# A change to a kernel

A Trainium2 kernel in raw Bass. Each change is traced through the code before it is run; then its result is given, and at the end why.

## The inputs

From the reference program:

~~~python
kernel_name = 'mk_gnn_ffn_d1_gnn_r8_c554b6'
~~~

The reference program's inputs, by name, type and shape:

~~~text
x: float32 [1250, 768]
src: int32 [20000]
dst: int32 [20000]
L0_gnn_Wsrc: float32 [2, 768, 768]
L0_gnn_bsrc: float32 [2, 768]
L0_gnn_Wdst: float32 [2, 768, 768]
L0_gnn_bdst: float32 [2, 768]
L0_gnn_attn: float32 [2, 8, 96]
L0_gnn_ln_w: float32 [2, 768]
L0_gnn_ln_b: float32 [2, 768]
L0_gnn_on_w: float32 [768]
L0_gnn_on_b: float32 [768]
L0_ffn_ln1_w: float32 [768]
L0_ffn_ln1_b: float32 [768]
L0_ffn_ln2_w: float32 [768]
L0_ffn_ln2_b: float32 [768]
L0_ffn_attn_qkv_w: float32 [768, 2304]
L0_ffn_attn_qkv_b: float32 [2304]
L0_ffn_attn_proj_w: float32 [768, 768]
L0_ffn_attn_proj_b: float32 [768]
L0_ffn_w_g: float32 [768, 8]
L0_ffn_exp_fc_w: float32 [8, 768, 3072]
L0_ffn_exp_fc_b: float32 [8, 1, 3072]
L0_ffn_exp_proj_w: float32 [8, 3072, 768]
L0_ffn_exp_proj_b: float32 [8, 1, 768]
~~~

## The kernel

This version passes the check below. Parts that the changes do not touch are left out, as marked.

~~~python
from contextlib import ExitStack
import concourse.bass as bass
from concourse import mybir
ALU = mybir.AluOpType
ACT = mybir.ActivationFunctionType
AX = mybir.AxisListType
F32 = mybir.dt.float32
F32R = mybir.dt.float32r
BF16 = mybir.dt.bfloat16
I32 = mybir.dt.int32
U32 = mybir.dt.uint32
N, D = 1250, 768
P, NT = 125, 10
KC = D // 128
# ... lines 15 to 21 stand in the diff
CH = 16
CE = E // CH
NH, HD = 12, 64
PAIRS = NH // 2
NX, F = 8, 4 * D
CAP = 390
SLOTS = NX * CAP
FG = 12
FJ = F // 128 // FG
ROWS = [(0, 128), (128, 128), (256, 128), (384, 6)]
# ... lines 32 to 36 left out
def past(t, n):
    return not isinstance(t, int) or t >= n
class Chain:
    def __init__(self, eng, sem, base=0):
        self.eng, self.sem, self.base, self.n = eng, sem, base, 0
    def do(self, ins):
        ins.then_inc(self.sem, 1)
        self.n += 1
    def wait(self):
        self.eng.wait_ge(self.sem, self.base + self.n)
# ... lines 47 to 49 left out
def laps(eng, n, body):
    body(0)
    with eng.Fori(1, n) as i:
        body(i)
def build(nc, a, out):
    with ExitStack() as top:
        def sb(name, shape, dt=F32, ctx=top):
            return ctx.enter_context(nc.sbuf_tensor(name, shape, dt))
        def ps(name, shape, ctx, dt=F32):
            return ctx.enter_context(nc.psum_tensor(name, shape, dt))
        live = []
        def sem(name):
            live.append(nc.alloc_semaphore(name=name))
            return live[-1]
# ... lines 64 to 73 left out
        hs_dram = dram("hs_dram", (N, DX))
        hd_dram = dram("hd_dram", (N, DX))
        logit_dram = dram("logit_dram", (GH, ETP * EP))
# ... lines 77 to 89 left out
        lanes = sb("lanes", [128, P], F32, edge)
        src_item = sb("src_item", [128, ITEMS], I32, edge)
        dst_idx = sb("dst_idx", [128, ETP], I32, edge)
        dst_rel = sb("dst_rel", [128, ITEMS], F32, edge)
# ... lines 94 to 98 left out
        def layer_norm(ch, source, dest, temps, w=None, b=None):
# ... lines 100 to 107 left out
            nc.vector.tensor_scalar(rstd[:, :], mv[:, :, 1], LN_EPS, None, ALU.add).then_inc(var_ready, 1)
# ... lines 109 to 124 left out
        def norm_temps(ctx, name):
            return (sb(f"{name}_stats", [P, NT, 12], F32, ctx), sb(f"{name}_mv", [P, NT, 2], F32, ctx),
                    sb(f"{name}_rstd", [P, NT], F32, ctx), sem(f"{name}_var_ready"), sem(f"{name}_std_ready"))
        def turn_pe(pe, source, bank, turned, taken):
            k = 0
            for c in range(KC):
                for t0, n in GROUPS:
                    if k >= len(bank):
                        pe.wait_ge(taken, k - len(bank) + 1)
                    for t in range(n):
                        ins = nc.tensor.transpose(bank[k % len(bank)][:, t * P:t * P + P],
                                                  source[:, t0 + t, c * 128:c * 128 + 128], ident[0:P, 0:P])
                    ins.then_inc(turned, 1)
                    k += 1
        def turn_act(act, dest, bank, turned, taken):
            k = 0
            for c in range(KC):
                for t0, n in GROUPS:
                    act.wait_ge(turned, k + 1)
                    nc.scalar.copy(dest[:, c, t0 * P:(t0 + n) * P], bank[k % len(bank)][:, 0:n * P]).then_inc(taken, 1)
                    k += 1
        TURNS = KC * len(GROUPS)
        with ExitStack() as ctx:
# ... lines 148 to 169 left out
            x_in, src_in, dst_in, dc_in = sem("x_in"), sem("src_in"), sem("dst_in"), sem("dc_in")
            padded, consts, iota_done = sem("padded"), sem("consts"), sem("iota_done")
            v0, src_turned, dst_turned = sem("v0"), sem("src_turned"), sem("dst_turned")
            floats, dst_f_ready, first_ready, below_ready, cut_ready = (
                sem("floats"), sem("dst_f_ready"), sem("first_ready"), sem("below_ready"), sem("cut_ready"))
            pair_ready, pair_out, pair_in, zeroed = sem("pair_ready"), sem("pair_out"), sem("pair_in"), sem("zeroed")
            full = ET - 1 - 128
            with nc.Block() as block:
                @block.sync
                def _(sp):
                    sp.dma_start(x[:, :, :], rows(a["x"])).then_inc(x_in, 16)
                    sp.wait_ge(padded, 2)
                    for name, ra, rb, s in (("src", rows_a, rows_b, src_in), ("dst", drows_a, drows_b, dst_in)):
                        v = a[name]
                        sp.dma_start(ra[:, :], v[0:128 * EP].rearrange("(t e) -> t e", e=EP)).then_inc(s, 16)
                        sp.dma_start(rb[0:full, :], v[128 * EP:(128 + full) * EP].rearrange("(t e) -> t e", e=EP)
                                     ).then_inc(s, 16)
                        sp.dma_start(rb[full:full + 1, 0:E - (ET - 1) * EP],
                                     v[(ET - 1) * EP:E].rearrange("(a e) -> a e", a=1)).then_inc(s, 16)
# ... lines 189 to 194 left out
                    sp.dma_start(pairs8[:, :], pair_dram.rearrange("(h c) k -> h (c k)", h=GH)).then_inc(pair_in, 16)
                @block.scalar
                def _(act):
                    act.wait_ge(consts, 3)
                    act.dma_start(slot_in[0:SLOTS, :].rearrange("(p r) d -> p r d", p=120),
                                  zero[:, :].unsqueeze(1).to_broadcast([120, SLOTS // 120, D])).then_inc(zeroed, 16)
# ... lines 201 to 231 left out
                def _(dve):
# ... lines 233 to 275 left out
                    dve.wait_ge(dc_in, 16 * GH)
# ... lines 277 to 284 left out
                    dve.sem_inc(pair_ready, 1)
# ... lines 286 to 293 left out
        with nc.Fori(0, L) as l:
            with ExitStack() as ctx:
# ... lines 296 to 302 left out
                w_in, b_in, turned, taken = sem("w_in"), sem("b_in"), sem("turned"), sem("taken")
                lin_done, v1 = sem("lin_done"), sem("v1_")
                stored = [sem(f"stored{k}_") for k in range(2)]
                PER = 3
                with nc.Block() as block:
                    @block.sync
                    def _(sp):
# ... lines 310 to 312 left out
                        for k, name in enumerate(("bsrc", "bdst")):
                            sp.dma_start(bias[:, k, :], spread(a[f"L0_gnn_{name}"][bass.ds(l, 1)].rearrange("a d -> (a d)"), P)).then_inc(b_in, 16)
                        sp.dma_start(att[:, :], spread(a["L0_gnn_attn"][bass.ds(l, 1)].rearrange("a h d -> (a h d)"), P)
                                     ).then_inc(b_in, 16)
                        for t in range(NT):
                            for k, table in enumerate((hs_dram, hd_dram)):
                                sp.wait_ge(v1, PER * (2 * t + k + 1) + 1)
                                sp.dma_start(table[t * P:t * P + P, :], rowx[k][:, :]).then_inc(stored[k], 16)
# ... lines 321 to 323 left out
                    def _(pe):
# ... lines 325 to 327 left out
                        for m in range(2 * NT):
# ... lines 329 to 331 left out
                            for half in range(2):
                                for c in range(KC):
                                    ins = nc.tensor.matmul(bank[2 * (m % 4) + half][0:P, 0:384],
                                                           hT[:, c, t * P:t * P + P],
                                                           w[k][:, c, 384 * half:384 * half + 384],
                                                           start=(c == 0), stop=(c == KC - 1))
                            ins.then_inc(lin_done, 1)
# ... lines 339 to 342 left out
                    def _(dve):
                        ch = Chain(dve, v1)
                        dve.wait_ge(b_in, 48)
                        ch.link(nc.vector.tensor_scalar(att[:, :], att[:, :], SLOPE, None, ALU.mult))
                        for m in range(2 * NT):
                            t, k = m // 2, m % 2
                            r = rowx[k]
                            dve.wait_ge(lin_done, m + 1)
                            if t:
                                dve.wait_ge(stored[k], 16 * t)
                            nc.vector.tensor_tensor(r[:, 0:384], bank[2 * (m % 4)][0:P, 0:384], bias[:, k, 0:384],
                                                    ALU.add)
                            ch.link(nc.vector.tensor_tensor(r[:, 384:D], bank[2 * (m % 4) + 1][0:P, 0:384],
                                                            bias[:, k, 384:D], ALU.add))
                            ch.link(nc.vector.tensor_tensor(prod[:, :], r[:, 0:D], att[:, :], ALU.mult))
                            ch.link(nc.vector.tensor_reduce(r[:, D:DX], prod[:, :].rearrange("p (h d) -> p h d", h=GH),
# ... lines 359 to 376 stand in the diff
                picked, handed = sem("picked"), sem("handed")
                got = [sem(f"got{k}_") for k in range(R)]
                z_ready, z_turned, relu_done, l_done, l_taken, l_out = (
                    sem("z_ready"), sem("z_turned"), sem("relu_done"), sem("l_done"),
                    sem("l_taken"), sem("l_out"))
                with nc.Block() as block:
                    @block.sync
                    def _(sp):
                        sp.dma_start(arow[:, :], a["L0_gnn_attn"][bass.ds(l, 1)].rearrange("a h d -> (a h d)")
# ... lines 386 to 395 stand in the diff
                        pool.wait_ge(mask0, 1)
                        nc.gpsimd.affine_select(out=a8[:, :, :], in_=a8[:, :, :], compare_op=ALU.is_ge, fill=0.0, base=0,
                                                pattern=[[128, KC], [-GD, GH]], channel_multiplier=1).then_inc(mask0, 1)
                        pool.wait_ge(mask0, 2)
                        nc.gpsimd.affine_select(out=a8[:, :, :], in_=a8[:, :, :], compare_op=ALU.is_ge, fill=0.0,
# ... lines 401 to 419 stand in the diff
                        dve.wait_ge(a_turned, 1)
                        nc.vector.tensor_copy(acol[:, :], ap_[:, 0:KC]).then_inc(v2, 1)
                        dve.wait_ge(v2, 1)
                        dve.wait_ge(mask0, 3)
# ... lines 424 to 442 stand in the diff
                        nc.tensor.transpose(ap_[:, 0:KC], arow[:, :], ident[0:KC, 0:KC]).then_inc(a_turned, 1)
                        pe.wait_ge(a8_ready, 1)
                        def turn(t, j):
                            pe.wait_ge(z_ready, t + 1)
                            if past(t, 2):
                                pe.wait_ge(relu_done, t - 1)
                            for c in range(KC):
                                ins = nc.tensor.transpose(zt[j % 2][:, c * 128:c * 128 + 128],
                                                          gs[:, j, c * 128:c * 128 + 128], ident[:, :])
# ... lines 452 to 460 stand in the diff
                            nc.tensor.matmul(at, gs[:, j, D:DX], ident[:, :], start=False, stop=True
                                             ).then_inc(l_done, 1)
                        def lap(i):
                            for j in range(R):
                                turn(R * i + j, j)
                                if j:
                                    logits(R * i + j - 1, i, j - 1)
                            logits(R * i + R - 1, i, R - 1)
                        laps(pe, LAPS, lap)
                    @block.scalar
                    def _(act):
                        def lap(i):
                            for j in range(R):
                                t = R * i + j
                                act.wait_ge(z_turned, t + 1)
                                if past(t, 2):
                                    act.wait_ge(l_done, t - 1)
                                nc.scalar.activation(rz[:, j % 2, 0:512], zt[j % 2][:, 0:512], ACT.Relu)
                                nc.scalar.activation(rz[:, j % 2, 512:D], zt[j % 2][:, 512:D], ACT.Relu
                                                     ).then_inc(relu_done, 1)
                        laps(act, LAPS, lap)
                end_stage()
            with ExitStack() as ctx:
# ... lines 484 to 493 left out
                lt_in, v3, ends_ready, ends_out, ends_in, tops_ready, tops_out, tops_in = (
                    sem(n) for n in ("lt_in", "v3_", "ends_ready", "ends_out", "ends_in", "tops_ready",
                                          "tops_out", "tops_in"))
                less_ready, ex_ready, ex_out, blank_ready = (
                    sem("less_ready"), sem("ex_ready"), sem("ex_out"), sem("blank_ready"))
                with nc.Block() as block:
                    @block.sync
                    def _(sp):
                        for g in range(GH):
                            sp.dma_start(lt[g * CH:g * CH + CH, :],
                                         logit_dram[g, 0:E].rearrange("(c e) -> c e", e=CE)).then_inc(lt_in, 16)
# ... lines 505 to 507 left out
                        sp.dma_start(ends8[:, :], pair_dram.rearrange("(h c) k -> h (c k)", h=GH)).then_inc(ends_in, 16)
                        sp.wait_ge(tops_ready, 1)
                        sp.dma_start(top_dram.rearrange("(h c) k -> h (c k)", h=GH), fwd8[:, :]).then_inc(tops_out, 16)
# ... lines 511 to 518 left out
                        sp.wait_ge(ex_out, 16 * (GH + 1))
# ... lines 520 to 524 left out
                    def _(dve):
                        ch = Chain(dve, v3)
                        nc.vector.memset(blank[:, :], 0.0).then_inc(blank_ready, 1)
                        dve.wait_ge(lt_in, 16 * GH)
                        ch.do(nc.vector.tensor_tensor_scan(fwd[:, :], change[:, 0:CE], lt[:, :], -BIG, ALU.add, ALU.max))
                        ch.do(nc.vector.tensor_tensor_scan(bwd[:, ::-1], change[:, CE:0:-1], lt[:, ::-1], -BIG,
                                                           ALU.add, ALU.max))
# ... lines 532 to 536 left out
                        dve.sem_inc(ends_ready, 1)
                        dve.wait_ge(ends_in, 16)
                        ch.do(nc.vector.tensor_tensor_scan(fwd8[:, :], change2[:, 0:2 * CH], ends8[:, :], -BIG,
                                                           ALU.add, ALU.max))
                        ch.do(nc.vector.tensor_tensor_scan(bwd8[:, ::-1], change2[:, 2 * CH:0:-1], ends8[:, ::-1], -BIG,
                                                           ALU.add, ALU.max))
                        ch.wait()
                        nc.vector.tensor_tensor(fwd8[:, :], fwd8[:, :], bwd8[:, :], ALU.max).then_inc(tops_ready, 1)
                        dve.wait_ge(tops_in, 16)
                        for k, e in enumerate((0, CE - 1)):
                            ch.link(nc.vector.tensor_scalar(pen[:, :], dstc[:, :], dstc[:, e:e + 1], -BIG,
                                                            ALU.not_equal, ALU.mult))
                            ch.link(nc.vector.scalar_tensor_tensor(out=fwd[:, :], in0=pen[:, :], scalar=tops[:, k:k + 1],
                                                                   in1=fwd[:, :], op0=ALU.add, op1=ALU.max))
                        ch.link(nc.vector.tensor_tensor(fwd[:, :], lt[:, :], fwd[:, :], ALU.subtract))
# ... lines 552 to 563 stand in the diff
                sinv = sb("sinv", [P, NT, GH], F32, ctx)
                neg = sb("neg", [P, 2, D], F32, ctx)
# ... lines 566 to 579 stand in the diff
                        sp.dma_start(lnw[:, :], spread(a["L0_gnn_ln_w"][bass.ds(l, 1)].rearrange("a d -> (a d)"), P)).then_inc(ln_in, 16)
                        sp.dma_start(lnb[:, :], spread(a["L0_gnn_ln_b"][bass.ds(l, 1)].rearrange("a d -> (a d)"), P)).then_inc(ln_in, 16)
                        for q in range(4):
                            if q >= 2:
                                sp.wait_ge(ex_turned, q - 1)
                            sp.dma_start(exr[:, q % 2, :], ex_dram[:, q * Q * EP:(q + 1) * Q * EP]
                                         ).then_inc(ex_in[q % 2], 16)
                    @block.gpsimd
                    def _(pool):
                        def lap(i):
                            for j in range(R):
                                t = R * i + j
# ... lines 592 to 627 stand in the diff
                        root(act, temps)
                    @block.vector
                    def _(dve):
                        ch = Chain(dve, v4)
                        ch.do(nc.vector.memset(acc[:, :, :], 0.0))
                        ch.do(nc.vector.memset(exT[:, ETP + NT - 1:, :], 0.0))
# ... lines 634 to 663 stand in the diff
                                weigh(t, i, j)
                                if past(t, 1):
                                    add(t - 1, (j - 1) % R)
                        laps(dve, LAPS, lap)
                        add(ITEMS - 1, R - 1)
                        dve.wait_ge(added, ITEMS)
                        ch = Chain(dve, v5)
                        ch.link(nc.vector.tensor_scalar(sinv[:, :, :], acc[:, :, D:DX], 1e-30, None, ALU.max))
                        ch.link(nc.vector.reciprocal(sinv[:, :, :], sinv[:, :, :]))
                        for t in range(NT):
                            o3 = acc[:, t, 0:D].rearrange("p (h d) -> p h d", h=GH)
                            ch.do(nc.vector.tensor_tensor(o3, o3, sinv[:, t, :].unsqueeze(2).to_broadcast([P, GH, GD]),
                                                          ALU.mult))
                        ch.wait()
                        def elu_tail(t):
                            dve.wait_ge(exp_done, t + 1)
                            ch.link(nc.vector.scalar_tensor_tensor(out=acc[:, t, 0:D], in0=acc[:, t, 0:D], scalar=0.0,
                                                                   in1=neg[:, t % 2, :], op0=ALU.max, op1=ALU.add))
                            ch.do(nc.vector.scalar_tensor_tensor(out=h[:, t, :], in0=acc[:, t, 0:D], scalar=-1.0,
                                                                 in1=h[:, t, :], op0=ALU.add, op1=ALU.add))
                        for t in range(NT):
                            nc.vector.tensor_scalar(neg[:, t % 2, :], acc[:, t, 0:D], 0.0, None, ALU.min
                                                    ).then_inc(neg_ready, 1)
# ... lines 687 to 694 left out
        with ExitStack() as ctx:
# ... lines 696 to 699 left out
            on_in, v6 = sem("on_in"), sem("v6")
# ... lines 701 to 719 left out
        with ExitStack() as ctx:
# ... lines 721 to 736 left out
            part = sb("part", [P, 2, 3], F32, ctx)
# ... lines 738 to 741 left out
            S = [ps(f"S{k}_", [128, 3, 512], ctx) for k in range(2)]
            O = [ps(f"O{k}_", [128, 512], ctx) for k in range(2)]
            banks = [S[k][:, b, :] for k in range(2) for b in range(3)]
            (ln1_in, v7, normed, turned, taken, brow_in, b_turned, b_taken, bv_in, masks, w_in, qk_done, v_done,
             qk_taken, v_taken, s_done, low_ready, p_ready, p_turned, pt_act, pt_dve, o_done, o_taken, v8) = (
                sem(n) for n in ("ln1_in", "v7", "t_normed", "t_turned", "t_taken", "brow_in", "b_turned",
# ... lines 748 to 757 left out
            with nc.Block() as block:
                @block.sync
                def _(sp):
# ... lines 761 to 765 left out
                    def lap(i):
                        if past(i, 1):
                            sp.wait_ge(v_done, 3 * i)
                        for k in range(3):
                            sp.dma_start(wp[:, :, k, :], qkv_w[:, :, k, bass.ds(i * 128, 128)]).then_inc(w_in, 16)
# ... lines 771 to 781 left out
                def _(pe):
# ... lines 783 to 797 left out
                    def lap(i):
                        pe.wait_ge(w_in, 48 * (i + 1))
                        for k in range(2):
                            for b, (s, m) in enumerate(CHUNKS):
                                for c in range(KC):
                                    ins = nc.tensor.matmul(S[k][:, b, 0:m], wp[:, c, k, :], tT[:, c, s:s + m],
                                                           start=(c == 0), stop=(c == KC - 1))
                            ins.then_inc(qk_done, 1)
                        pe.wait_ge(qk_taken, 6 * i + 3)
                        for b, (t0, m) in enumerate(GROUPS):
                            for t in range(m):
                                for c in range(KC):
                                    ins = nc.tensor.matmul(S[0][0:P, b, t * 128:t * 128 + 128],
                                                           tT[:, c, (t0 + t) * P:(t0 + t) * P + P], wp[:, c, 2, :],
                                                           start=(c == 0), stop=(c == KC - 1))
                            ins.then_inc(v_done, 1)
# ... lines 814 to 816 left out
                        for n in range(IT + 1):
# ... lines 818 to 822 left out
                            if n < IT:
                                pe.wait_ge(p_ready, IT * i + n + 1)
                                for b, m in groups(n):
                                    for t in range(m):
                                        ins = nc.tensor.transpose(
# ... lines 828 to 830 left out
                            if n >= 1:
# ... lines 832 to 837 left out
                                for t in range(qi + 1):
                                    ins = nc.tensor.matmul(O[m % 2][0:P, 0:HD],
# ... lines 840 to 845 left out
                def _(act):
# ... lines 847 to 849 left out
                    def lap(i):
                        for k, to in enumerate((qT, kT)):
                            act.wait_ge(qk_done, 2 * i + k + 1)
                            for b, (s, m) in enumerate(CHUNKS):
                                nc.scalar.activation(to[:, s:s + m], S[k][:, b, 0:m], ACT.Identity,
                                                     bias=bcol[:, bass.ds(i + k * KC, 1)]).then_inc(qk_taken, 1)
                        for n in range(IT + 1):
                            if n < IT:
                                act.wait_ge(low_ready, IT * i + n + 1)
                                if n >= 2 or past(i, 1):
                                    act.wait_ge(p_turned, IT * i + n - 1)
                                    act.wait_ge(pt_dve, IT * i + n - 1)
                                for b, m in groups(n):
                                    ins = nc.scalar.activation(prob[:, n % 2, 4 * b * P:(4 * b + m) * P],
                                                               S[n % 2][0:P, b, 0:m * P], ACT.Exp,
                                                               bias=low[:, n % 2:n % 2 + 1], scale=HD ** -0.5,
                                                               accum_out=part[:, n % 2, b:b + 1])
                                ins.then_inc(p_ready, 1)
                            if n >= 1:
                                m = n - 1
                                act.wait_ge(p_turned, IT * i + m + 1)
                                if m >= 2 or past(i, 1):
                                    act.wait_ge(o_done, IT * i + m - 1)
                                k = groups(m)[0][1] * P
                                nc.scalar.copy(pT[:, m % 2, 0, 0:k], S[m % 2][0:P, 0, 0:k]).then_inc(pt_act, 1)
                    laps(act, PAIRS, lap)
                @block.vector
                def _(dve):
# ... lines 878 to 884 left out
                    def lap(i):
# ... lines 886 to 926 left out
        with ExitStack() as ctx:
# ... lines 928 to 935 left out
            wo_in, b_in, turned, taken, done, v9 = (
                sem(n) for n in ("wo_in", "bo_in", "o_turned", "oT_taken", "proj_done", "v9"))
            with nc.Block() as block:
# ... lines 939 to 946 left out
                def _(pe):
# ... lines 948 to 950 left out
                    for t in range(NT):
                        if t >= 4:
                            pe.wait_ge(v9, 3 * (t - 4) + 1)
                        for k in range(2):
                            for c in range(KC):
                                ins = nc.tensor.matmul(bank[2 * (t % 4) + k][0:P, 0:384], oT[:, c, t * P:t * P + P],
# ... lines 957 to 978 left out
        with ExitStack() as ctx:
# ... lines 980 to 986 left out
            which = sb("which", [P, NT, NX], U32, ctx)
# ... lines 988 to 990 left out
            hot = sb("hot", [P, 2, NT, NX], F32, ctx)
# ... lines 992 to 1001 left out
            turned, taken, wg_in, made, lg_done, gap_ready, exp_done, hot_ready, counted, v10, slots_ready, sent = (
                sem(n) for n in ("u_turned", "uT_taken", "wg_in", "made", "lg_done", "gap_ready", "gap_exp",
                                 "hot_ready", "counted", "v10", "slots_ready", "sent"))
            with nc.Block() as block:
# ... lines 1006 to 1009 left out
                def _(pool):
# ... lines 1011 to 1019 left out
                    for k in range(2):
                        for t in range(NT):
                            b = k * NT + t
                            nc.gpsimd.indirect_dma_start(
                                out=slot_in, in_=o[:, t, :], in_offset=None,
                                out_offset=bass.IndirectOffsetOnAxis(ap=slot_write[:, b:b + 1], axis=0)
# ... lines 1026 to 1028 left out
                def _(pe):
# ... lines 1030 to 1032 left out
                    for t in range(NT):
                        for c in range(KC):
                            ins = nc.tensor.matmul(lg_p[0:P, t * NX:t * NX + NX], uT[:, c, t * P:t * P + P],
# ... lines 1036 to 1101 left out
        with ExitStack() as ctx:
# ... lines 1103 to 1145 left out
            with nc.Block() as block:
                @block.sync
                def _(sp):
# ... lines 1149 to 1153 left out
                    def lap(e):
                        for g in range(FG):
                            if g >= R or past(e, 1):
                                sp.wait_ge(wf_split, FG * e + g - R + 1)
                            sp.dma_start(wf[:, g % R, :, :], fc_w[:, bass.ds(e * KC, KC), g * FW:(g + 1) * FW]
                                         ).then_inc(wf_in[g % R], 16)
                            if g >= R or past(e, 1):
                                sp.wait_ge(wj_split, FG * e + g - R + 1)
                            sp.dma_start(wj[:, g % R, :, :], pj_w[:, bass.ds(e * TILES + g * FJ, FJ), :]
                                         ).then_inc(wj_in[g % R], 16)
# ... lines 1164 to 1189 left out
                def _(pe):
# ... lines 1191 to 1196 left out
                    def product(bank, weights, moving, start, stop):
                        for k, (p, q) in enumerate(((0, 0), (0, 1), (1, 0))):
                            ins = nc.tensor.matmul(bank, weights[p], moving[q], start=(start and k == 0),
                                                   stop=(stop and k == 2))
                        return ins
                    def turn_in(e, c, bank):
                        pe.wait_ge(xs_in, 32 * (e + 1))
                        for s0, n in ROWS:
                            ins = nc.tensor.transpose(bank[:, s0:s0 + n],
# ... lines 1206 to 1208 left out
                    def turn_out(i, bank):
                        s0, n = ROWS[i // 2]
                        for c in range(3):
                            ins = nc.tensor.transpose(bank[0:n, c * 128:c * 128 + 128],
                                                      yT[:, 3 * (i % 2) + c, s0:s0 + n], ident[:, :])
                        ins.then_inc(y_turned, 1)
                    def lap(e, last):
# ... lines 1216 to 1227 left out
                        def up(g):
                            pe.wait_ge(wf_split, FG * e + g + 1)
                            for j in range(FJ):
                                bank = claim()
                                for c in range(KC):
                                    ins = product(bank[:, 0:CAP],
# ... lines 1234 to 1236 left out
                        def down(g, turns):
# ... lines 1238 to 1241 left out
                            for j in range(FJ):
                                for c in range(KC):
                                    ins = product(accu[c][:, 0:CAP],
# ... lines 1245 to 1273 left out
                def _(act):
                    act.wait_ge(bias_taken, 3)
                    def lap(e, last):
                        def high_fc(g):
                            act.wait_ge(wf_in[g % R], 16 * (FG // R * e + g // R + 1))
                            if g >= 2 or past(e, 1):
                                act.wait_ge(up_done, TILES * e + (g - 1) * FJ)
                            nc.scalar.activation(wf_part[0][:, g % 2, :, :], wf[:, g % R, :, :], ACT.Copy
                                                 ).then_inc(wf_high, 1)
                        if not past(e, 1):
                            high_fc(0)
                        for g in range(FG):
                            if not (last and g == FG - 1):
                                high_fc(g + 1)
                            act.wait_ge(wj_in[g % R], 16 * (FG // R * e + g // R + 1))
                            if g >= 2 or past(e, 1):
                                act.wait_ge(pj_done, FG * e + g - 1)
                            nc.scalar.activation(wj_part[0][:, g % 2, :, :], wj[:, g % R, :, :], ACT.Copy
                                                 ).then_inc(wj_high, 1)
                            for j in range(FJ):
                                i = g * FJ + j
                                act.wait_ge(up_done, TILES * e + i + 1)
                                if i >= 2 or past(e, 1):
                                    act.wait_ge(hid_split, TILES * e + i - 1)
                                nc.scalar.activation(hid[:, i % 2, :], ring[i % 2][:, 0:CAP], ACT.Gelu,
                                                     bias=fb[:, bass.ds(e * TILES + i, 1)]).then_inc(up_taken, 1)
                    expert_laps(act, lap)
                @block.vector
                def _(dve):
# ... lines 1303 to 1324 left out
                    def lap(e, last):
                        def low_fc(g):
                            dve.wait_ge(wf_high, FG * e + g + 1)
                            low(wf_part[1][:, g % 2, :, :], wf[:, g % R, :, :], wf_part[0][:, g % 2, :, :]
                                ).then_inc(wf_split, 1)
                        if not past(e, 1):
                            low_fc(0)
                        for g in range(FG):
                            if not (last and g == FG - 1):
                                low_fc(g + 1)
                            dve.wait_ge(wj_high, FG * e + g + 1)
                            low(wj_part[1][:, g % 2, :, :], wj[:, g % R, :, :], wj_part[0][:, g % 2, :, :]
                                ).then_inc(wj_split, 1)
                            if g == 0 and past(e, 1):
                                take_sums(e - 1)
                            for j in range(FJ):
                                i = g * FJ + j
                                dve.wait_ge(up_taken, TILES * e + i + 1)
                                if j == 0 and (g >= 2 or past(e, 1)):
                                    dve.wait_ge(pj_done, FG * e + g - 1)
                                nc.vector.tensor_copy(hid_part[0][:, g % 2, j, :], hid[:, i % 2, :]
                                                      ).then_inc(hid_high, 1)
                                dve.wait_ge(hid_high, TILES * e + i + 1)
                                low(hid_part[1][:, g % 2, j, :], hid[:, i % 2, :], hid_part[0][:, g % 2, j, :]
                                    ).then_inc(hid_split, 1)
                            if g in (1, 2) and past(e, 1):
                                if g == 1 and past(e, 2):
                                    dve.wait_ge(stored, 32 * (e - 1))
                                for i in range((g - 1) * YU // 2, g * YU // 2):
                                    take_rows(e - 1, i)
                        if not last:
                            for c in range(KC):
                                split_slots(e + 1, c)
# ... lines 1358 to 1365 left out
        with ExitStack() as ctx:
            got_row = sb("got_row", [P, 4, 2, D], F32, ctx)
            got = [sem(f"got_row{k}") for k in range(4)]
            v11, summed, stored = sem("v11"), sem("out_summed"), sem("out_stored")
            with nc.Block() as block:
                @block.gpsimd
                def _(pool):
                    for t in range(NT):
                        if t >= 4:
                            pool.wait_ge(summed, t - 3)
                        for k in range(2):
                            nc.gpsimd.indirect_dma_start(
                                out=got_row[:, t % 4, k, :], out_offset=None, in_=slot_out,
                                in_offset=bass.IndirectOffsetOnAxis(
# ... lines 1380 to 1418 left out
~~~

## The check

Each version is built for the chip and then run in the instruction-level simulator with its race detector on. The run must end, and the outputs must be finite and agree with the reference within bounds. A version can fail by a data race, a semaphore race, a deadlock, NaN or inf, wrong values, a read of memory that it has not written, or a refusal by the build. The simulator fills memory that was never written with NaN and refuses most reads of bytes that still belong to an earlier tile.

## Change 1, to the kernel above

~~~diff
--- before.py
+++ after.py
@@ -15,7 +15,7 @@
 E, EP = 20000, 128
 ET = -(-E // EP)
 ETP = 160
-ITEMS = 172
+ITEMS = 174
 GH, GD = 8, D // 8
 DX = D + GH
 L = 2
@@ -359,18 +359,19 @@
                                                             AX.X, ALU.add))
                 end_stage()
             with ExitStack() as ctx:
-                R = 4
+                R = 8
+                HALF = R // 2
                 LAPS = ETP // R
                 gs = sb("gs", [128, R, DX], F32, ctx)
                 gd = sb("gd", [128, R, DX], F32, ctx)
-                cur = sb("cur", [128, R, 2], I32, ctx)
+                cur = sb("cur", [128, 2, R], I32, ctx)
                 rz = sb("rz", [128, 2, D], F32, ctx)
                 acol = sb("acol", [128, KC], F32, ctx)
                 arow = sb("arow", [KC, 128], F32, ctx)
                 a8 = sb("a8", [128, KC, GH], F32, ctx)
-                lg = sb("lg", [GH, R * EP], F32, ctx)
+                lg = sb("lg", [GH, 2, HALF * EP], F32, ctx)
                 zt = [ps(f"zt{k}_", [128, 1024], ctx) for k in range(2)]
-                lp = ps("lp", [128, 512], ctx)
+                lp = [ps(f"lp{k}_", [128, HALF * EP], ctx) for k in range(2)]
                 ap_ = ps("ap_", [128, 512], ctx)
                 a_in, a_turned, mask0, a8_ready, v2 = (sem("a_in"), sem("a_turned"), sem("mask0_"),
                                                        sem("a8_ready"), sem("v2_"))
@@ -386,10 +387,12 @@
                                      .rearrange("(c p) -> c p", p=128)).then_inc(a_in, 16)
                         sp.sem_inc(l_out, 16)
                         def lap(i):
-                            sp.wait_ge(l_taken, i + 1)
-                            sp.dma_start(logit_dram[:, bass.ds(i * (R * EP), R * EP)], lg[:, :]).then_inc(l_out, 16)
+                            for half in range(2):
+                                sp.wait_ge(l_taken, 2 * i + half + 1)
+                                sp.dma_start(logit_dram[:, bass.ds(i * (R * EP) + half * (HALF * EP), HALF * EP)],
+                                             lg[:, half, :]).then_inc(l_out, 16)
                         laps(sp, LAPS, lap)
-                        sp.wait_ge(l_out, 16 * (LAPS + 1))
+                        sp.wait_ge(l_out, 16 * (2 * LAPS + 1))
                     @block.gpsimd
                     def _(pool):
                         nc.gpsimd.memset(a8[:, :, :], 1.0 - SLOPE).then_inc(mask0, 1)
@@ -401,19 +404,23 @@
                                                 base=GD - 1, pattern=[[-128, KC], [GD, GH]], channel_multiplier=-1
                                                 ).then_inc(mask0, 1)
                         def lap(i):
-                            for j in range(R):
-                                t = R * i + j
-                                if past(t, R):
-                                    pool.wait_ge(l_done, t - R + 1)
-                                nc.gpsimd.tensor_copy(cur[:, j, 0:1], src_item[:, bass.ds(t, 1)]).then_inc(picked, 1)
-                                nc.gpsimd.tensor_copy(cur[:, j, 1:2], dst_idx[:, bass.ds(t, 1)]).then_inc(picked, 1)
-                                pool.wait_ge(picked, 2 * t + 2)
-                                pool.sem_inc(handed, 1)
-                                for k, (g, table) in enumerate(((gs, hs_dram), (gd, hd_dram))):
-                                    nc.gpsimd.indirect_dma_start(
-                                        out=g[:, j, :], out_offset=None, in_=table,
-                                        in_offset=bass.IndirectOffsetOnAxis(ap=cur[:, j, k:k + 1], axis=0)
-                                    ).then_inc(got[j], 16)
+                            for half in range(2):
+                                t0 = R * i + half * HALF
+                                if past(i, 1):
+                                    pool.wait_ge(z_ready, t0 - R + HALF)
+                                at = slice(half * HALF, half * HALF + HALF)
+                                nc.gpsimd.tensor_copy(cur[:, 0, at], src_item[:, bass.ds(t0, HALF)]).then_inc(picked, 1)
+                                nc.gpsimd.tensor_copy(cur[:, 1, at], dst_idx[:, bass.ds(t0, HALF)]).then_inc(picked, 1)
+                                pool.wait_ge(picked, 4 * i + 2 * half + 2)
+                                for j in range(half * HALF, half * HALF + HALF):
+                                    if past(i, 1):
+                                        pool.wait_ge(l_done, R * i + j - R + 1)
+                                    pool.sem_inc(handed, 1)
+                                    for k, (g, table) in enumerate(((gs, hs_dram), (gd, hd_dram))):
+                                        nc.gpsimd.indirect_dma_start(
+                                            out=g[:, j, :], out_offset=None, in_=table,
+                                            in_offset=bass.IndirectOffsetOnAxis(ap=cur[:, k, j:j + 1], axis=0)
+                                        ).then_inc(got[j], 16)
                         laps(pool, LAPS, lap)
                     @block.vector
                     def _(dve):
@@ -424,19 +431,21 @@
                         nc.vector.tensor_tensor(a8[:, :, :], a8[:, :, :],
                                                 acol[:, :].unsqueeze(2).to_broadcast([128, KC, GH]), ALU.mult
                                                 ).then_inc(a8_ready, 1)
-                        def take(laps_done):
-                            dve.wait_ge(l_done, R * laps_done)
-                            dve.wait_ge(l_out, 16 * laps_done)
-                            nc.vector.tensor_copy(lg[:, :], lp[0:GH, 0:R * EP]).then_inc(l_taken, 1)
+                        def take(done, half):
+                            dve.wait_ge(l_done, HALF * done)
+                            dve.wait_ge(l_out, 16 * (done - 1))
+                            nc.vector.tensor_copy(lg[:, half, :], lp[half][0:GH, :]).then_inc(l_taken, 1)
                         def lap(i):
                             for j in range(R):
                                 dve.wait_ge(got[j], 32 * (i + 1))
                                 nc.vector.tensor_tensor(gs[:, j, :], gs[:, j, :], gd[:, j, :], ALU.add
                                                         ).then_inc(z_ready, 1)
-                                if j == 1 and past(i, 1):
-                                    take(i)
+                                if j == 2 and past(i, 1):
+                                    take(2 * i, 1)
+                                if j == 2 + HALF:
+                                    take(2 * i + 1, 0)
                         laps(dve, LAPS, lap)
-                        take(LAPS)
+                        take(2 * LAPS, 1)
                     @block.tensor
                     def _(pe):
                         pe.wait_ge(a_in, 16)
@@ -452,9 +461,9 @@
                             ins.then_inc(z_turned, 1)
                         def logits(t, i, j):
                             pe.wait_ge(relu_done, t + 1)
-                            if j == 0 and past(i, 1):
-                                pe.wait_ge(l_taken, i)
-                            at = lp[0:GH, j * EP:j * EP + EP]
+                            if j % HALF == 0 and past(i, 1):
+                                pe.wait_ge(l_taken, 2 * i + j // HALF - 1)
+                            at = lp[j // HALF][0:GH, j % HALF * EP:j % HALF * EP + EP]
                             for c in range(KC):
                                 nc.tensor.matmul(at, a8[:, c, :], rz[:, j % 2, c * 128:c * 128 + 128],
                                                  start=(c == 0), stop=False)
@@ -552,12 +561,15 @@
                         dve.sem_inc(less_ready, 1)
                 end_stage()
             with ExitStack() as ctx:
-                R = 4
+                R = 6
                 LAPS = ITEMS // R
+                ACT_HEADS = 2
+                DVE_HEADS = GH - ACT_HEADS
                 Q = ETP // 4
                 acc = sb("acc", [P, NT, DX], F32, ctx)
                 gr = sb("gr", [128, R, DX], F32, ctx)
                 cur = sb("curb", [128, R], I32, ctx)
+                rel = sb("rel", [128, R], F32, ctx)
                 oh = sb("oh", [128, R, P], F32, ctx)
                 exr = sb("exr", [GH, 2, Q * EP], F32, ctx)
                 exT = sb("exT", [128, ITEMS, GH], F32, ctx)
@@ -566,14 +578,17 @@
                 lnw = sb("lnw", [P, D], F32, ctx)
                 lnb = sb("lnb", [P, D], F32, ctx)
                 temps = norm_temps(ctx, "lng")
-                sums = [ps(f"sums{k}_", [128, 2, 512], ctx) for k in range(R)]
+                SUMS = R // 2
+                sums = [ps(f"sums{k}_", [128, 2, 512], ctx) for k in range(SUMS)]
+                turned_ex = [sums[0][:, 0, :], sums[0][:, 1, :], sums[1][:, 0, :], sums[1][:, 1, :]]
                 ex_in = [sem(f"ex_in{k}_") for k in range(2)]
                 ln_in, ex_turned, ex_taken, v4, v5 = (sem(n) for n in ("ln_in", "ex_turned", "ex_taken", "v4_",
                                                                             "v5_"))
                 picked, handed = sem("picked2_"), sem("handed2_")
                 got = [sem(f"got2{k}_") for k in range(R)]
-                weighed, summed, added, neg_ready, exp_done = (
-                    sem(n) for n in ("weighed", "summed", "added", "neg_ready", "exp_done"))
+                weighed, weighed_act, hot, summed, added, neg_ready, exp_done, exT_ready = (
+                    sem(n) for n in ("weighed", "weighed_act", "hot_item", "summed", "added", "neg_ready", "exp_done",
+                                     "exT_ready"))
                 with nc.Block() as block:
                     @block.sync
                     def _(sp):
@@ -592,36 +607,54 @@
                                 if past(t, R):
                                     pool.wait_ge(summed, t - R + 1)
                                 nc.gpsimd.tensor_copy(cur[:, j:j + 1], src_item[:, bass.ds(t, 1)]).then_inc(picked, 1)
-                                pool.wait_ge(picked, t + 1)
+                                nc.gpsimd.tensor_copy(rel[:, j:j + 1], dst_rel[:, bass.ds(t, 1)]).then_inc(picked, 1)
+                                pool.wait_ge(picked, 2 * t + 2)
                                 pool.sem_inc(handed, 1)
                                 nc.gpsimd.indirect_dma_start(
                                     out=gr[:, j, :], out_offset=None, in_=hs_dram,
                                     in_offset=bass.IndirectOffsetOnAxis(ap=cur[:, j:j + 1], axis=0)
                                 ).then_inc(got[j], 16)
+                                nc.gpsimd.tensor_scalar(oh[:, j, :], lanes[:, :], rel[:, j:j + 1], None,
+                                                        ALU.is_equal).then_inc(hot, 1)
                         laps(pool, LAPS, lap)
                     @block.tensor
                     def _(pe):
                         for q in range(4):
                             pe.wait_ge(ex_in[q % 2], 16 * (q // 2 + 1))
                             for t in range(Q):
-                                ins = nc.tensor.transpose(sums[q][:, 0, t * GH:t * GH + GH],
+                                ins = nc.tensor.transpose(turned_ex[q][:, t * GH:t * GH + GH],
                                                           exr[:, q % 2, t * EP:t * EP + EP], ident[0:GH, 0:GH])
                             ins.then_inc(ex_turned, 1)
                         pe.wait_ge(ex_taken, 4)
                         def lap(i):
                             for j in range(R):
                                 t = R * i + j
-                                pe.wait_ge(weighed, 3 * t + 3)
-                                if past(t, R):
-                                    pe.wait_ge(added, t - R + 1)
+                                pe.wait_ge(weighed, t + 1)
+                                pe.wait_ge(weighed_act, t + 1)
+                                pe.wait_ge(hot, t + 1)
+                                if past(t, SUMS):
+                                    pe.wait_ge(added, t - SUMS + 1)
                                 for k in range(2):
-                                    ins = nc.tensor.matmul(sums[j][0:P, k, 0:DX // 2], oh[:, j, :],
+                                    ins = nc.tensor.matmul(sums[j % SUMS][0:P, k, 0:DX // 2], oh[:, j, :],
                                                            gr[:, j, k * (DX // 2):(k + 1) * (DX // 2)],
                                                            start=True, stop=True)
                                 ins.then_inc(summed, 1)
                         laps(pe, LAPS, lap)
                     @block.scalar
                     def _(act):
+                        act.wait_ge(exT_ready, 1)
+                        def lap(i):
+                            for j in range(R):
+                                t = R * i + j
+                                act.wait_ge(got[j], 16 * (i + 1))
+                                for g in range(DVE_HEADS, GH):
+                                    part = gr[:, j, g * GD:(g + 1) * GD]
+                                    nc.scalar.activation(part, part, ACT.Copy,
+                                                         scale=exT[:, bass.ds(t, 1), g:g + 1]
+                                                         .rearrange("p a h -> p (a h)"))
+                                nc.scalar.copy(gr[:, j, D:DX], exT[:, bass.ds(t, 1), :].rearrange("p a h -> p (a h)")
+                                               ).then_inc(weighed_act, 1)
+                        laps(act, LAPS, lap)
                         for t in range(NT):
                             act.wait_ge(neg_ready, t + 1)
                             nc.scalar.activation(neg[:, t % 2, :], neg[:, t % 2, :], ACT.Exp).then_inc(exp_done, 1)
@@ -634,30 +667,28 @@
                         for q in range(4):
                             dve.wait_ge(ex_turned, q + 1)
                             nc.vector.tensor_copy(exT[:, q * Q:(q + 1) * Q, :],
-                                                  sums[q][:, 0, 0:Q * GH].rearrange("p (t h) -> p t h", h=GH)
+                                                  turned_ex[q][:, 0:Q * GH].rearrange("p (t h) -> p t h", h=GH)
                                                   ).then_inc(ex_taken, 1)
                         dve.wait_ge(ex_taken, 4)
                         for k in range(NT - 1):
                             t = nc.vector.value_load(cut_tile[0:1, k:k + 1], min_val=0, max_val=ETP - 1)
                             ch.do(nc.vector.tensor_copy(exT[:, ETP + k:ETP + k + 1, :], exT[:, bass.ds(t, 1), :]))
                         ch.wait()
+                        dve.sem_inc(exT_ready, 1)
                         def weigh(t, i, j):
-                            e = exT[:, bass.ds(t, 1), :]
+                            e = exT[:, bass.ds(t, 1), 0:DVE_HEADS]
                             dve.wait_ge(got[j], 16 * (i + 1))
-                            g3 = gr[:, j, 0:D].rearrange("p (h d) -> p h d", h=GH)
+                            g3 = gr[:, j, 0:DVE_HEADS * GD].rearrange("p (h d) -> p h d", h=DVE_HEADS)
                             nc.vector.tensor_tensor(
-                                g3, g3, e.rearrange("p a h -> p h a").to_broadcast([128, GH, GD]), ALU.mult
+                                g3, g3, e.rearrange("p a h -> p h a").to_broadcast([128, DVE_HEADS, GD]), ALU.mult
                             ).then_inc(weighed, 1)
-                            nc.vector.tensor_copy(gr[:, j, D:DX], e.rearrange("p a h -> p (a h)")).then_inc(weighed, 1)
-                            nc.vector.tensor_scalar(oh[:, j, :], lanes[:, :], dst_rel[:, bass.ds(t, 1)], None,
-                                                    ALU.is_equal).then_inc(weighed, 1)
                         def add(t, j):
                             w = nc.vector.value_load(win[0:1, bass.ds(t, 1)], min_val=0, max_val=NT - 1)
                             dve.wait_ge(summed, t + 1)
                             if past(t, 1):
                                 dve.wait_ge(added, t)
                             to = acc[:, bass.ds(w, 1), :].rearrange("p a (k n) -> p (a k) n", k=2)
-                            nc.vector.tensor_tensor(to, to, sums[j][0:P, :, 0:DX // 2], ALU.add).then_inc(added, 1)
+                            nc.vector.tensor_tensor(to, to, sums[j % SUMS][0:P, :, 0:DX // 2], ALU.add).then_inc(added, 1)
                         def lap(i):
                             for j in range(R):
                                 t = R * i + j
~~~

### Trace

1. Hunks in order.
 - ITEMS 172 to 174: widths of `src_item`, `dst_rel`, `exT`.
 - Logit stage buffers: R 4 to 8, HALF=4, LAPS=20; `gs`, `gd`, `cur`, `lg` [8,2,512]; `lp` becomes two PSUM tensors.
 - SP store: two stores per lap, counted on `l_taken` and `l_out`.
 - Pool gathers: indices picked by halves, with waits on `z_ready`, `l_done`, `picked`.
 - DVE `take(done, half)` and PE `logits`: new thresholds on `l_taken`, `l_out`.
 - Aggregation stage: R=6, three `sums` pairs, `turned_ex`, `rel`, new semaphores `weighed_act`, `hot`, `exT_ready`.
 - Pool builds `oh`. ACT scales heads 6 and 7 and fills columns D:DX. DVE keeps heads 0 to 5.

2. ITEMS. 160+10-1=169 real items, padded to 174 = 6*29 laps. `exT[:, ETP + NT - 1:, :]` is zeroed from 169 to 173, so the added items weigh zero. The padding of `src_item`, `dst_rel` and `win` is written in omitted lines; nothing is concluded from them.

3. Space. In the logit stage `zt` takes 2*2 banks, `lp` 2 and `ap_` 1: 7 of 8. `lp` is 4*128*4 = 2048 B, exactly one bank. In the aggregation stage `sums` takes 3*2 = 6. For SBUF, `gs` and `gd` grow by 24832 B together and `gr` by 6208 B. The full totals rest on omitted allocations.

4. Pool gathers, first stage. Lap 0 has no waits. For lap 1, half 0, t0=8, so `z_ready` >= 8-8+4 = 4: items 0..3 were summed, hence gathered, and `cur[:, :, 0:4]` may be rewritten. Half 1 asks for 8. `picked` reaches 4i+2*half+2 after two copies per half: 2, 4, 6. Before slot j is refilled, `l_done` >= 8i+j-7 covers PE's last read of `gs[:, j]`, and that read followed the `z_ready` of the add that read `gd`. Slots are safe.

5. PE against DVE on `lp`. Lap 1, j=0 waits `l_taken` >= 1, the take of lap 0's half 0; j=4 waits 2, which DVE performs at lap 1, j=2. For lap 10 these are 19 and 20. At j=6 DVE waits `l_done` >= 8i+4. PE needs turn(8i+4) before logits(8i+3), and DVE has already issued that add. At j=2 it waits 8i, which PE's trailing logits of lap i-1 supplies. No cycle forms.

6. Store and refill of `lg`. DVE runs take(1,0) in lap 0, take(2,1) and take(3,0) in lap 1, and ends with take(40,1). Take n overwrites the half that store n-2 reads. SP first does `sp.sem_inc(l_out, 16)`, and each store adds 16. The wait `dve.wait_ge(l_out, 16 * (done - 1))` asks at n=3 for 32: the initial 16 plus 16 from store 1. Arithmetically the total matches. Does the value identify store 1, though?

7. Which increments can be outstanding at take(3)? SP issues store 1 after `l_taken` >= 1 and store 2 after `l_taken` >= 2. The second value comes from take(2), whose own wait is `l_out` >= 16, met by the initial increment alone. SP has no wait on `l_out` inside the lap. So store 2 can be issued with store 1 unfinished, and both post to `l_out`. DVE may then see 32 made of 16, part of store 1 and part of store 2. The Trainium skill's DMA page says that engines finish independently, that completion is not FIFO per issuing engine, and that two DMAs in flight on one semaphore can satisfy a threshold before the earlier has landed.

8. Could another line order store 1 before take(3)? `l_done` >= 12 comes from PE, which waits `relu_done` and `l_taken`, neither tied to a store. Pool's waits concern `z_ready`, `l_done` and its own `picked` and `mask0`. The final `sp.wait_ge(l_out, 16 * (2 * LAPS + 1))` is a full total, but comes after the loop. Nothing does. The old code had take n wait for store n-1, leaving one store in flight; the second `lg` half removed that property while keeping a single semaphore. At a middle lap, i=10, take(21) wants 320 with stores 19 and 20 possibly open: the same. The consequence is also an overwrite of `lg[:, 0, :]` under a DMA read.

9. Aggregation, PE and DVE. Slot t%3 equals j%3 because R=6 is a multiple of SUMS=3. PE item 3 waits `added` >= 1; lap 1, j=0 (t=6) waits 4. DVE issues add(t-1) after weigh(t), so PE's demand for adds through t-3 is always behind it. `add(t - 1, (j - 1) % R)` at j=0 picks slot 5, bank pair 2, the pair item t-1 used. The four `turned_ex` regions are distinct banks of `sums[0]` and `sums[1]`, each 320 columns, and `pe.wait_ge(ex_taken, 4)` precedes reuse.

10. Aggregation, ACT and Pool. ACT scales columns 576:768 and writes 768:776; DVE writes 0:576; both after `got[j]`. ACT reads `exT` after `exT_ready`, which follows `ch.wait()` on the cut copies and the zeroed tail, and DVE's `ex_taken` wait. Only the last ACT op increments `weighed_act`; the skill gives ACT a strict FIFO queue. Pool's `oh` reads `rel` after `picked` >= 2t+2, and refill waits `summed` >= t-5, which implies PE saw `hot`. No Pool operand there is in PSUM, so the rule barring Pool from PSUM is kept.

11. Forecast. The only fault found is the `l_out` wait at take(3), which increments of stores 1 and 2 can both meet. It exists by structure from lap 1 onward, so a detector should report it whatever the timing. A data race on `lg` would be its consequence, met second. Deadlock, wrong indices and PSUM conflicts closed above. The remaining doubt is whether the checker treats two stores on SP's queue as ordered.

Verdict before the run: it fails with a semaphore race (chance of passing: 13 in 100).

### Result

The version failed with a semaphore race.

~~~text
SemaphoreRace: DVE (I-1376) waits for semaphore $120 l_out >= 32, which can be met by SP (I-1095) (incremented it to 32) and also by SP (I-1097) (incremented it to 48): on hardware the wait may pass after either.
~~~

## Trying a fix

Steps 6 to 8 found this fault. In take(3, 0), DVE waits for `l_out` >= 32; SP's store of half 0 brings it to 32 and the store of half 1, which may be in flight beside it, to 48. Each half needs its own semaphore, with the wait counted per half.

~~~diff
--- before.py
+++ after.py
@@ -380,5 +380,5 @@
                 z_ready, z_turned, relu_done, l_done, l_taken, l_out = (
                     sem("z_ready"), sem("z_turned"), sem("relu_done"), sem("l_done"),
-                    sem("l_taken"), sem("l_out"))
+                    sem("l_taken"), [sem(f"l_out{k}_") for k in range(2)])
                 with nc.Block() as block:
                     @block.sync
@@ -386,12 +386,14 @@
                         sp.dma_start(arow[:, :], a["L0_gnn_attn"][bass.ds(l, 1)].rearrange("a h d -> (a h d)")
                                      .rearrange("(c p) -> c p", p=128)).then_inc(a_in, 16)
-                        sp.sem_inc(l_out, 16)
+                        for half in range(2):
+                            sp.sem_inc(l_out[half], 16)
                         def lap(i):
                             for half in range(2):
                                 sp.wait_ge(l_taken, 2 * i + half + 1)
                                 sp.dma_start(logit_dram[:, bass.ds(i * (R * EP) + half * (HALF * EP), HALF * EP)],
-                                             lg[:, half, :]).then_inc(l_out, 16)
+                                             lg[:, half, :]).then_inc(l_out[half], 16)
                         laps(sp, LAPS, lap)
-                        sp.wait_ge(l_out, 16 * (2 * LAPS + 1))
+                        for half in range(2):
+                            sp.wait_ge(l_out[half], 16 * (LAPS + 1))
                     @block.gpsimd
                     def _(pool):
@@ -434,5 +436,5 @@
                         def take(done, half):
                             dve.wait_ge(l_done, HALF * done)
-                            dve.wait_ge(l_out, 16 * (done - 1))
+                            dve.wait_ge(l_out[half], 8 * (done + 1 - half))
                             nc.vector.tensor_copy(lg[:, half, :], lp[half][0:GH, :]).then_inc(l_taken, 1)
                         def lap(i):
~~~

For half 0, `done` is 2i+1 and the wait 16(i+1); for half 1, `done` is 2i and the wait 16i. Both count the initial 16 and every earlier store of that half. The next store of a half follows its take, so no uncounted increment can meet the wait. Each final total is 16 + 16*20 = 336. One more semaphore is used. The main risk is a second fault in the rewritten aggregation stage that this one hid. Chance of passing: 84 in 100.

The patched version passed the check.

The pass confirms that a semaphore per half, counted by `8 * (done + 1 - half)`, closes the race; the patched version was not run on a chip. This is a cure: each take now waits for its own half's earlier stores, while the stores of the two halves may still overlap, so nothing of the change is given up. A second semaphore is not the only mend: a wait for `16 * done`, the total of all stores issued by then, would also close the race, but it would give up that overlap.

## Why change 1 failed

The deciding rule is on the Trainium skill's DMA page: when two DMAs in flight share one semaphore, a wait for less than their total can pass before the earlier has landed, because the later one's completions fill the count. Before the change, each take waited for all stores issued so far. A chip is exposed too: the stores have 8 rows, so by that page k is 8 and the sequencer writes 8 at once for each; 16+8+8 = 32 before any data has moved, and `lg[:, 0, :]` could be overwritten under the read (not run on a chip).

The trace in hindsight. The forecast before the first run was right, and steps 6 to 8 decided it.

One small claim is false: step 4 says that lap 0 has no waits, but `pool.wait_ge(picked, 4 * i + 2 * half + 2)` runs in lap 0 too, as the step's own count of `picked` shows; the forecast does not rest on it. The result settles the doubt in step 11 for this wait: the checker does not count the increments of these two stores, issued by SP with no wait on `l_out` between them, as ordered. Steps 2 and 3 left padding and space to omitted lines; the patched version keeps those sizes, so its pass covers both for the check.

To carry over. When DMAs share one semaphore, as the stores of two buffer halves do here, check which increments each wait leaves uncounted. An uncounted one is safe if it is ordered after the wait or after the increments that the wait counted; if it is ordered after neither, the wait does not show which store has landed.
